# A change to a kernel

A Trainium2 kernel in raw Bass. Each change is traced through the code before it is run; then its result is given, and at the end why.

## The inputs

The reference program's inputs, by name, type and shape:

~~~text
x: float32 [32, 64, 256]
cond_1024: float32 [32, 256]
L0_cond_W_q: float32 [256, 256]
L0_cond_b_q: float32 [256]
L0_cond_W_kv: float32 [256, 512]
L0_cond_b_kv: float32 [512]
L0_cond_no_op_k: float32 [1, 16, 1, 16]
L0_cond_no_op_v: float32 [1, 16, 1, 16]
L0_cond_W_proj: float32 [256, 256]
L0_cond_b_proj: float32 [256]
L0_ffn_router_w: float32 [256, 8]
L0_ffn_router_b: float32 [8]
L0_ffn_w1: float32 [8, 256, 1024]
L0_ffn_b1: float32 [8, 1024]
L0_ffn_w2: float32 [8, 1024, 256]
L0_ffn_b2: float32 [8, 256]
L1_cond_gate_w: float32 [768, 4]
L1_cond_gate_b: float32 [4]
L1_cond_time_w: float32 [256, 8]
L1_cond_time_b: float32 [8]
L1_cond_ew1: float32 [4, 256, 1024]
L1_cond_eb1: float32 [4, 1024]
L1_cond_ew2: float32 [4, 1024, 256]
L1_cond_eb2: float32 [4, 256]
L1_cond_sw1: float32 [256, 1024]
L1_cond_sb1: float32 [1024]
L1_cond_sw2: float32 [1024, 256]
L1_cond_sb2: float32 [256]
L1_ffn_Wr: float32 [256, 8]
L1_ffn_br: float32 [8]
L1_ffn_W1: float32 [8, 256, 1024]
L1_ffn_b1: float32 [8, 1024]
L1_ffn_W2: float32 [8, 1024, 256]
L1_ffn_b2: float32 [8, 256]
L2_cond_Wx: float32 [256, 256]
L2_cond_Wh: float32 [256, 256]
L2_cond_b: float32 [256]
L2_ffn_Wr: float32 [256, 8]
L2_ffn_W1: float32 [8, 256, 1024]
L2_ffn_b1: float32 [8, 1024]
L2_ffn_W2: float32 [8, 1024, 256]
L2_ffn_b2: float32 [8, 256]
L3_cond_w_q: float32 [256, 256]
L3_cond_b_q: float32 [256]
L3_cond_w_k: float32 [256, 256]
L3_cond_b_k: float32 [256]
L3_cond_w_v: float32 [256, 256]
L3_cond_b_v: float32 [256]
L3_cond_w_o: float32 [256, 256]
L3_cond_b_o: float32 [256]
L3_cond_w_f1: float32 [256, 1024]
L3_cond_b_f1: float32 [1024]
L3_cond_w_f2: float32 [1024, 256]
L3_cond_b_f2: float32 [256]
L3_cond_w_ada: float32 [256, 1536]
L3_cond_b_ada: float32 [1536]
L3_ffn_w_gate: float32 [704, 256]
L3_ffn_w_up: float32 [704, 256]
L3_ffn_w_down: float32 [256, 704]
~~~

## The kernel

This version passes the check below. Parts that the changes do not touch are left out, as marked.

~~~python
from collections import namedtuple
from contextlib import ExitStack
from itertools import accumulate
import numpy as np
import concourse.bass as bass
from concourse import mybir
ALU = mybir.AluOpType
ACT = mybir.ActivationFunctionType
F32 = mybir.dt.float32
BF16 = mybir.dt.bfloat16
I32 = mybir.dt.int32
U32 = mybir.dt.uint32
AX = mybir.AxisListType
P = 128
B = 32
S = 64
D = 256
N = B * S
NT = N // P
# ... lines 20 to 22 left out
BLK = 512
# ... lines 24 to 34 left out
class Sems:
# ... lines 36 to 40 left out
    def of_pool_dma(self, name):
        return self.kept.enter_context(self.nc.semaphore(name))
# ... lines 43 to 61 left out
def setup_phase(nc, sem, st, x, cond):
    loaded, const0, const1 = sem("setup_loaded"), sem("setup_const0"), sem("setup_const1")
    turned, kept = sem("setup_turned"), sem("setup_kept")
    with nc.sbuf_tensor("cond_rows", [B, D], F32) as cond_rows, \
            nc.psum_tensor("cond_ps", [P, KC, B], F32) as cond_ps, nc.Block() as block:
# ... lines 67 to 72 left out
        def _(pool):
            pool.memset(st.ident[:, :], 0.0).then_inc(const0, 1)
# ... lines 75 to 77 left out
            pool.affine_select(out=st.ident[:, :], in_=st.ident[:, :], compare_op=ALU.not_equal, fill=1.0,
# ... lines 79 to 82 left out
        def _(pe):
            pe.wait_ge(loaded, 16)
            pe.wait_ge(const1, 2)
            for c in range(KC):
                last = pe.transpose(cond_ps[:, c, :], cond_rows[:, c * P:(c + 1) * P], st.ident[0:B, 0:B])
# ... lines 88 to 93 left out
def turn_phase(nc, sem, st, tag, src, dst):
    turned, kept = sem(tag + "_turned"), sem(tag + "_kept")
    with nc.psum_tensor(tag + "_ps", [P, 8, 4, P], F32) as ps, nc.Block() as block:
        @block.tensor
        def _(pe):
            for g in range(KC * NB):
                c, b = g // NB, g % NB
                for j in range(TPB):
                    last = pe.transpose(ps[:, g, j, :], src[:, b * TPB + j, c * P:(c + 1) * P], st.ident[:, :])
# ... lines 103 to 117 left out
def l0_cond_phase(nc, sem, st, srcT, dstT, W_q, b_q, W_kv, b_kv, no_op_k, no_op_v, W_proj, b_proj):
    J, G, HH = NB, 4, H // KC
    R = P
    with ExitStack() as mem:
# ... lines 122 to 172 left out
        def _(pe):
            pe.wait_ge(rows_in, 80)
            pe.transpose(k_ps[:, 384:384 + 6 * KC], rows[:, :], st.ident[0:6 * KC, 0:6 * KC]).then_inc(rows_turned, 1)
            pe.wait_ge(wkv_in, 16)
            pe.wait_ge(vec_kept, 1)
            for i in range(2 * KC):
                for k in range(KC):
                    last = pe.matmul(k_ps[:, i * B:(i + 1) * B], wkv[:, k, i * P:(i + 1) * P], st.condT[:, k, :], start=(k == 0),
                                     stop=(k == KC - 1), skip_group_check=True)
            last.then_inc(kv_made, 1)
            pe.wait_ge(wq_in, 16)
            for c in range(KC):
                for k in range(KC):
                    last = pe.transpose(u_ps[:, c, k * P:(k + 1) * P], wq[:, k, c * P:(c + 1) * P], st.ident[:, :])
# ... lines 187 to 189 left out
            for k in range(KC):
                for c in range(KC):
                    last = pe.matmul(s_ps[:, k, c * D:(c + 1) * D], wqT[:, c, k * P:(k + 1) * P], dk[:, c, :], start=True, stop=True,
                                     skip_group_check=True)
                last.then_inc(toward_made, 1)
            pe.wait_ge(toward_kept, 1)
            for c in range(KC):
                last = pe.matmul(s_ps[0:1, 0, c * D:(c + 1) * D], vec[:, c:c + 1], dk[:, c, :], start=True, stop=True,
                                 skip_group_check=True)
# ... lines 199 to 201 left out
            for i in range(KC):
                for c in range(KC):
                    last = pe.matmul(k_ps[:, 256 + i:257 + i], wp[:, c, i * P:(i + 1) * P], vec[:, 4 * KC + c:4 * KC + c + 1],
                                     start=(c == 0), stop=(c == KC - 1), skip_group_check=True)
            last.then_inc(const_made, 1)
            def spread(j):
# ... lines 208 to 210 left out
                for c in range(KC):
                    last = pe.matmul(u_ps[:, 0, :], dv[:, c, j * R:(j + 1) * R], wp[:, c, :], start=(c == 0), stop=(c == KC - 1),
                                     skip_group_check=True)
                last.then_inc(values_made, 1)
            def score(j):
# ... lines 216 to 220 left out
                for k in range(KC):
                    for g in range(G):
                        pe.matmul(s_ps[g * 32:(g + 1) * 32, j % 2, 0:R], toward[:, k, at(g)], srcT[:, k, tokens(g)], start=(k == 0),
                                  stop=False, skip_group_check=True)
                for g in range(G):
                    last = pe.matmul(s_ps[g * 32:(g + 1) * 32, j % 2, 0:R], offset[:, at(g)], st.ones[:, :], start=False, stop=True,
                                     skip_group_check=True)
                last.then_inc(scored, 1)
            def project(j):
# ... lines 230 to 233 left out
                for c in range(KC):
                    for g in range(G):
                        rows_g = slice(g * 32, (g + 1) * 32)
                        last = pe.matmul(o_ps[:, g, c * R:(c + 1) * R], values[rows_g, j, c * P:(c + 1) * P], part[rows_g, j, :],
                                         start=True, stop=True, skip_group_check=True)
# ... lines 239 to 303 left out
                dve.tensor_scalar(e[:, 1, j, :], s_ps[:, j % 2, 0:R], 0.0, None, ALU.min).then_inc(parted, 1)
            def weigh(j):
                dve.wait_ge(exped, j + 1)
                dve.tensor_tensor(den[:, j, :], e[:, 0, j, :], e[:, 1, j, :], ALU.add).then_inc(summed, 1)
                dve.wait_ge(summed, j + 1)
                dve.reciprocal(den[:, j, :], den[:, j, :]).then_inc(inverted, 1)
                dve.tensor_tensor(part[:, j, :].rearrange("p (a s) -> p a s", a=2), e[:, 1, j, :].rearrange("p (a s) -> p a s", a=2),
                                  bc(twin[:, :], 2, S), ALU.mult).then_inc(weighed, 1)
                dve.wait_ge(inverted, j + 1)
                dve.wait_ge(weighed, j + 1)
                dve.tensor_tensor(part[:, j, :], part[:, j, :], den[:, j, :], ALU.mult).then_inc(masked, 1)
            split(0)
            for j in range(J):
                if j + 1 < J:
                    split(j + 1)
                weigh(j)
# ... lines 320 to 325 stand in the diff
    return ins
ROW = D + 8
PADS = BLK
NS = PADS // P
FOUND = P // 4
F16 = mybir.dt.float16
class DispatchConstants:
    def __init__(self, nc, sem, mem, tag, padded):
        sb = lambda name, shape, dt=F32: mem.enter_context(nc.sbuf_tensor(f"{tag}_{name}", shape, dt))
        self.zero = sb("zero", [P, NS, ROW]) if padded else None
        self.notfirst, self.tile = sb("notfirst", [P, E8, NT]), sb("tile", [P, E8, NT])
        self.places = sb("places", [P, P, NT], F16)
        self.grouped = sb("grouped", [P, FOUND, E8, NT], BF16)
        self.pad, self.first = sb("pad", [P, 16])[:, 0:NS], sb("first", [P, 16])
        self.cleared, self.made = sem(tag + "_cleared"), sem(tag + "_consts_made")
        self.count = 7 if padded else 6
# ... lines 342 to 353 left out
def dispatch_phase(nc, sem, st, tag, srcT, rows, sums, raw, consts, first_expert, ada=None):
# ... lines 355 to 357 left out
    with ExitStack() as mem:
# ... lines 359 to 367 left out
        pos_ps = mem.enter_context(nc.psum_tensor(tag + "_pos_ps", [P, 512], F32))
        found_ps = mem.enter_context(nc.psum_tensor(tag + "_found_ps", [P, 512], F32))
        row_ps = mem.enter_context(nc.psum_tensor(tag + "_row_ps", [P, 512], F32))
# ... lines 371 to 393 left out
        def _(pe):
            pe.wait_ge(mask_in, 1)
            pe.matmul(pos_ps[:, 0:NT * E8], st.tri[:, :], flat(st.mask[:, :, :]), start=True, stop=False)
            pe.matmul(pos_ps[:, 0:NT * E8], st.ones[:, :], flat(prior[:, :, :]), start=False, stop=True).then_inc(pos_made, 1)
            for g in range(NT // 2):
                if g >= 4:
                    pe.wait_ge(kept, g - 3)
                for i in range(2):
                    for c in range(KC):
                        last = pe.transpose(t_ps[:, g % 4, i, c * P:(c + 1) * P], srcT[:, c, (2 * g + i) * P:(2 * g + i + 1) * P],
                                            st.ident[:, :])
                last.then_inc(turned, 1)
            first_expert.turn_bias(pe, st, row_ps[:, 256:256 + E8 * FC])
            pe.wait_ge(grouped_made, 1)
            for e in range(0, E8, 2):
                pe.wait_ge(hot_made, e + 2)
                for t in range(NT):
                    for i in (e, e + 1):
                        g, m = i % G, i // G
# ... lines 413 to 418 stand in the diff
            last.then_inc(rows_made, 1)
        @block.scalar
        def _(act):
            act.activation(tok[:, :, D:ROW], st.gates[:, :, :], ACT.Copy).then_inc(gates_in, 1)
            for g in range(NT // 2):
                act.wait_ge(turned, g + 1)
                act.activation(tok[:, 2 * g:2 * g + 2, 0:D], t_ps[:, g % 4, :, :], ACT.Copy).then_inc(kept, 1)
            first_expert.keep_bias(act, row_ps[:, 256:256 + E8 * FC])
            first_expert.second_bias_high(act)
            first_expert.w1_high(act, raw, 0)
            first_expert.w1_high(act, raw, 1)
            first_expert.second_bias_pair(act)
            act.wait_ge(found_made, 1)
            act.activation(found[:, :, :], found_ps[:, 0:E8 // G * P].rearrange("p (m n) -> p m n", n=P), ACT.Copy).then_inc(found_kept, 1)
        @block.vector
        def _(dve):
# ... lines 435 to 440 left out
            link(dve.tensor_tensor(flat(key[:, :, :]), pos_ps[:, 0:NT * E8], flat(st.mask[:, :, :]), ALU.mult))
# ... lines 442 to 461 left out
            got = row_ps[:, 0:E8 * C].rearrange("p (e c) -> p e c", c=C)[:, :, 0:3 * NS].rearrange("p e (j k) -> p e j k", k=3)
# ... lines 463 to 487 left out
class FirstExpert:
# ... lines 489 to 503 left out
    def turn_bias(self, pe, st, ps):
        pe.wait_ge(self.b_in, 16)
        pe.transpose(ps, st.b1rows[:, :], st.ident[0:E8 * FC, 0:E8 * FC]).then_inc(self.b_turned, 1)
# ... lines 507 to 532 left out
def routed_moe_phase(nc, sem, st, tag, rows, sums, slots, raw, func, weights, first_expert, res_in, following):
# ... lines 534 to 545 left out
    HB = 4
    order_of = lambda e: range(J) if e + 1 < E8 else tile_order
    with ExitStack() as mem:
# ... lines 549 to 555 left out
        h_ps = mem.enter_context(nc.psum_tensor(tag + "_h_ps", [P, HB, 512], F32))
        y_ps = mem.enter_context(nc.psum_tensor(tag + "_y_ps", [P, 2, 2, D], F32))
        x_ps = mem.enter_context(nc.psum_tensor(tag + "_x_ps", [P, KC, 512], F32))
# ... lines 559 to 590 left out
        def _(pe):
            def turn(e):
                if e >= 1:
                    pe.wait_ge(x_ready, e)
                for j, (a, r) in enumerate(tiles):
                    pe.wait_ge(gathered[(e % 3) * J + j], 16 * (e // 3 + 1))
                    for k in range(KC):
                        last = pe.transpose(x_ps[:, k, a:a + r], taken[0:r, e % 3, j, k * P:(k + 1) * P], st.ident[0:r, 0:r])
                last.then_inc(x_turned, 1)
            def up(e):
                pe.wait_ge(x_ready, e + 1)
                pe.wait_ge(w1_split, 2 * (e + 1))
                for f in range(FC):
# ... lines 604 to 606 left out
                    for k in range(KC):
                        last = split_products(pe, h_ps[:, f % HB, 0:slots], [w[:, k, f * P:(f + 1) * P] for w in w1s[e % 2]],
                                              [x[:, k, :] for x in xs], k == 0, k == KC - 1)
                    last.then_inc(up_done, 1)
            def down(e):
# ... lines 612 to 616 left out
                for j, (_, r) in enumerate(tiles):
                    pe.matmul(y_ps[0:r, j // 2, j % 2, :], two_ones[:, 0:r], b2_pair[:, e * D:(e + 1) * D],
                              start=(j % 2 == 0), stop=False, skip_group_check=True)
                def products(f, j):
                    a, r = tiles[j]
                    for i, (h, w) in enumerate(((0, 0), (0, 1), (1, 0))):
                        last = pe.matmul(y_ps[0:r, j // 2, j % 2, :], hs[h][:, f, a:a + r], w2s[e % 2][w][:, f, :],
                                         start=False, stop=(f == FC - 1 and i == 2), skip_group_check=True)
                    return last
                if e + 1 < E8:
                    for f in range(FC):
                        pe.wait_ge(h_ready, e * FC + f + 1)
                        for j in range(J):
                            last = products(f, j)
                    last.then_inc(y_done, 1)
                else:
                    for i, j in enumerate(tile_order):
                        if i >= 2:
                            pe.wait_ge(scaled, e * J + i - 1)
                        for f in range(FC):
                            if i == 0:
# ... lines 638 to 649 stand in the diff
            def rows_hi(e):
                act.wait_ge(x_turned, e + 1)
                act.activation(xs[0][:, :, :], x_ps[:, :, 0:slots], ACT.Copy).then_inc(x_hi, 1)
            rows_hi(0)
            for e in range(E8):
                for f in range(FC):
                    n = e * FC + f
                    act.wait_ge(up_done, n + 1)
                    act.activation(hs[0][:, f, :], h_ps[:, f % HB, 0:slots], func, bias=b1T[:, n:n + 1])
                    if n >= HB:
                        act.wait_ge(h_ready, n - HB + 1)
                    act.activation(hf[:, f % HB, :], h_ps[:, f % HB, 0:slots], func,
                                   bias=b1T[:, n:n + 1]).then_inc(act_done, 1)
                if e + 1 < E8:
                    rows_hi(e + 1)
            following.prepare(act, st, b1T[:, 0:1])
# ... lines 666 to 726 left out
class State:
    def __init__(self, nc, stack, sem):
# ... lines 729 to 732 left out
        self.ident = sb("ident", [P, P])
# ... lines 734 to 754 left out
class Router:
    def __init__(self, nc, sem, mem, tag, biased, weights):
# ... lines 757 to 763 left out
        self.ps = mem.enter_context(nc.psum_tensor(tag + "_ps", [P, 512], F32))
# ... lines 765 to 767 left out
        self.pos_ps = mem.enter_context(nc.psum_tensor(tag + "_pos_ps", [P, 512], F32))
# ... lines 769 to 774 left out
    def make_products(self, pe, srcT):
        pe.wait_ge(self.w_in, 16)
        for k in range(KC):
            for g in range(NB):
                last = pe.matmul(self.products_ps[g * GC:(g + 1) * GC, :], self.w[:, k, :], srcT[:, k, g * BLK:(g + 1) * BLK],
                                 start=(k == 0), stop=(k == KC - 1), skip_group_check=True)
# ... lines 781 to 784 left out
    def turn_products(self, pe, st):
        pe.wait_ge(self.products_kept, 1)
        for j in range(TPB):
            last = pe.transpose(self.ps[:, j * P:(j + 1) * P], self.logitsT[:, j * P:(j + 1) * P], st.ident[:, :])
# ... lines 789 to 819 left out
    def prefix(self, pe, st, mask, prior, nth):
        flat = lambda ap: ap.rearrange("p e t -> p (e t)")
        pe.wait_ge(self.mask_made, nth)
        pe.matmul(self.pos_ps[:, 0:NT * E8], st.tri[:, :], flat(mask), start=True, stop=False)
        pe.matmul(self.pos_ps[:, 0:NT * E8], st.ones[:, :], flat(prior), start=False, stop=True).then_inc(self.pos_made, 1)
    def pos(self):
        return self.pos_ps[:, 0:NT * E8].rearrange("p (e t) -> p e t", t=NT)
# ... lines 827 to 836 left out
        before = sb("before", [P, E8, E8])
# ... lines 838 to 886 left out
def l2_router_phase(nc, sem, st, srcT, accT, wanted, consts):
    BITS = 30
    WAYS = 3
    STEPS = BITS // 2
    with ExitStack() as mem:
# ... lines 892 to 901 left out
        part, cand, count, room = (sb(x, [P, n]) for x, n in (("part", WAYS), ("cand", WAYS), ("count", E8), ("room", E8)))
# ... lines 903 to 924 left out
        def _(pe):
# ... lines 926 to 928 left out
            pe.transpose(t_ps[:, 0:P], r.g[:, :, :].rearrange("p t e -> p (t e)"), st.ident[:, :]).then_inc(turned, 1)
            pe.wait_ge(same_made, 1)
            for i in range(STEPS):
# ... lines 932 to 934 left out
                if i < NT // 2:
                    if i >= 3:
                        pe.wait_ge(rows_kept, i - 2)
                    for j in range(2):
                        for c in range(KC):
                            last = pe.transpose(rows_ps[:, i % 3, j, c * P:(c + 1) * P],
                                                accT[:, c, (2 * i + j) * P:(2 * i + j + 1) * P], st.ident[:, :])
                    last.then_inc(rows_turned, 1)
            pe.wait_ge(levelled, 1)
            pe.transpose(t_ps[:, P:2 * P], levels[:, :], st.ident[:, :]).then_inc(spread, 1)
# ... lines 945 to 958 left out
        def _(dve):
# ... lines 960 to 999 left out
            link(dve.tensor_scalar(room[:, :], cnt_ps[:, 0:E8], -1.0, float(CHOSEN) + 0.5, ALU.mult, ALU.add))
            r.prefix_inputs(dve, link, mask[:, :, :], notfirst[:, :, :], running[:, :, :], prior[:, :, :])
            dve.wait_ge(r.pos_made, 1)
            link(dve.tensor_tensor(running[:, :, :], r.pos(), bc(room[:, :], 2, NT), ALU.is_lt))
# ... lines 1004 to 1006 left out
class L1CondSmall:
# ... lines 1008 to 1015 left out
    def prepare(self, act, st, spare):
        act.activation(self.act_cond[:, :, :], st.condT[:, :, :], ACT.Silu)
        act.activation(spare, st.ones[:, 0:1], ACT.Gelu_apprx_tanh)
# ... lines 1019 to 1035 left out
def l1_cond_phase(nc, sem, st, srcT, accT, w1s, w2s, small, back, ew1, ew2, next_w1, next_w2, next_small):
    HB = 4
    UNITS = NB + ROUTED
    B1, B2 = 0, (E4 + 1) * FC
    with ExitStack() as mem:
# ... lines 1041 to 1055 left out
        above, equal, before = sb("above", [B, E4, E4]), sb("equal", [B, E4, E4]), sb("before", [B, E4, E4])
# ... lines 1057 to 1065 left out
        h_ps = mem.enter_context(nc.psum_tensor("c1_h_ps", [P, HB, BLK], F32))
        y_ps = mem.enter_context(nc.psum_tensor("c1_y_ps", [P, 2, KC, BLK], F32))
        ps, spread_ps = y_ps[:, 1, :, :], y_ps[:, 0, 1, :]
# ... lines 1069 to 1122 left out
        def _(pe):
            def turn(b):
# ... lines 1125 to 1127 left out
                for c in range(KC):
                    for j in range(TPB):
                        last = pe.transpose(y_ps[:, b % 2, c, j * P:(j + 1) * P], st.res[:, b * TPB + j, c * P:(c + 1) * P],
                                            st.ident[:, :])
                last.then_inc(rows_turned, 1)
            def up(u, between=()):
# ... lines 1134 to 1137 left out
                for f in range(FC):
# ... lines 1139 to 1141 left out
                    for k in range(KC):
                        last = split_products(pe, h_ps[:, f % HB, :], [w[:, k, f * P:(f + 1) * P] for w in w1s[i % 2]],
# ... lines 1144 to 1161 left out
            def turn_biases():
                pe.wait_ge(b_in, 64)
                n = (E4 + 1) * (FC + KC)
                pe.transpose(h_ps[:, HB - 1, 0:n], st.b1rows[0:n, :], st.ident[0:n, 0:n]).then_inc(b_turned, 1)
# ... lines 1166 to 1173 left out
                pe.wait_ge(agg_done, 1)
                for a in range(3):
                    for k in range(KC):
                        pe.matmul(ps[0:B, 1, 0:E4], agg[:, a, k, :], gw[:, a, k, :], start=(a + k == 0), stop=False)
                pe.matmul(ps[0:B, 1, 0:E4], st.ones[0:1, 0:B], gb[:, :], start=False, stop=True).then_inc(made, 1)
            def count_chosen():
                pe.wait_ge(selected, 1)
                pe.matmul(ps[:, 0, 0:E4], st.ones[0:B, :], chosen[:, :], start=True, stop=True, skip_group_check=True)
                pe.matmul(ps[0:B, 0, E4:2 * E4], st.tri[0:B, 0:B], chosen[:, :], start=False, stop=True,
                          skip_group_check=True).then_inc(counted, 1)
            def spread_list():
                pe.wait_ge(listed, 1)
                pe.wait_ge(y_free, 1)
                for e in range(E4):
                    last = pe.matmul(spread_ps[:, 0:2 * ROUTED * SLOTS], st.ones[0:B, :], hot[:, e, :, :].rearrange("b w s -> b (w s)"),
                                     start=(e == 0), stop=(e == E4 - 1))
# ... lines 1190 to 1195 stand in the diff
            up(1, {4: count_chosen})
            pe.wait_ge(counts_kept, 1)
            down(1)
            up(2, {2: spread_list})
            pe.wait_ge(columns_set, 1)
            down(2)
            for u in range(3, UNITS):
                up(u)
                down(u)
        @block.scalar
        def _(act):
            act.wait_ge(b_turned, 1)
            act.activation(bT[:, :], h_ps[:, HB - 1, 0:(E4 + 1) * (FC + KC)], ACT.Copy).then_inc(b_kept, 1)
            act.wait_ge(rows_turned, 1)
            act.activation(xs[0][0][:, :, :], y_ps[:, 0, :, :], ACT.Copy).then_inc(x_hi, 1)
# ... lines 1211 to 1241 left out
            for u in range(UNITS):
                b = bias(u)
                for f in range(FC):
                    n = u * FC + f
                    act.wait_ge(up_done, n + 1)
                    act.activation(hs[0][:, f, :], h_ps[:, f % HB, :], ACT.Gelu_apprx_tanh, bias=b[:, f:f + 1])
                    if n >= HB:
                        act.wait_ge(h_ready, n - HB + 1)
                    act.activation(hf[:, f % HB, :], h_ps[:, f % HB, :], ACT.Gelu_apprx_tanh, bias=b[:, f:f + 1]).then_inc(act_done, 1)
# ... lines 1251 to 1434 left out
def l1_ffn_phase(nc, sem, st, srcT, accT, w1s, w2s, small, W1, W2, later, recurrence):
    STEPS, THRESH = 25, 1e-9
    MIDS = 3
    HB = 4
# ... lines 1439 to 1441 left out
    with ExitStack() as mem:
# ... lines 1443 to 1463 left out
        h_ps = mem.enter_context(nc.psum_tensor("m1_h_ps", [P, HB, BLK], F32))
        y_ps = mem.enter_context(nc.psum_tensor("m1_y_ps", [P, 2, KC, BLK], F32))
# ... lines 1466 to 1511 left out
        def _(pe):
            def up(u):
# ... lines 1514 to 1518 left out
                for f in range(FC):
# ... lines 1520 to 1522 left out
                    for k in range(KC):
                        last = split_products(pe, h_ps[:, f % HB, :], [w[:, k, f * P:(f + 1) * P] for w in w1s[e % 2]],
# ... lines 1525 to 1528 left out
            def turn_logits():
                pe.wait_ge(products_kept, 1)
                for j in range(TPB):
                    last = pe.transpose(l_ps[:, j * P:(j + 1) * P], logitsT[:, j * P:(j + 1) * P], st.ident[:, :])
# ... lines 1533 to 1550 left out
            pe.transpose(h_ps[:, HB - 1, 0:E8 * FC], st.b1rows[:, :], st.ident[0:E8 * FC, 0:E8 * FC])
            pe.transpose(h_ps[:, HB - 1, E8 * FC:E8 * (FC + KC)], b2rows[:, :], st.ident[0:E8 * KC, 0:E8 * KC]).then_inc(b_turned, 1)
            pe.wait_ge(wr_in, 16)
            for k in range(KC):
                for g in range(NB):
                    last = pe.matmul(lT_ps[g * GC:(g + 1) * GC, :], wr[:, k, :], srcT[:, k, blk(g)], start=(k == 0),
                                     stop=(k == KC - 1), skip_group_check=True)
            last.then_inc(products_made, 1)
            pe.wait_ge(b_kept, 2)
            for u in range(UNITS):
# ... lines 1561 to 1563 left out
                if u == NB - 1:
                    pe.wait_ge(gates_set, 1)
                    pe.wait_ge(y_kept, KEPT)
                    pe.transpose(t_ps, gates[:, :, :].rearrange("p t e -> p (t e)"), st.ident[:, :]).then_inc(gates_turned, 1)
# ... lines 1568 to 1570 left out
        def _(act):
# ... lines 1572 to 1575 left out
            act.activation(bT[:, :], h_ps[:, HB - 1, 0:E8 * FC], ACT.Copy).then_inc(b_kept, 1)
            act.activation(b2T[:, :], h_ps[:, HB - 1, E8 * FC:E8 * (FC + KC)], ACT.Copy).then_inc(b_kept, 1)
# ... lines 1578 to 1580 left out
            for u in range(UNITS):
                for f in range(FC):
# ... lines 1583 to 1585 left out
                    act.activation(hs[0][:, f, :], h_ps[:, f % HB, :], ACT.Relu, bias=bT[:, at:at + 1])
                    if n >= HB:
                        act.wait_ge(h_ready, n - HB + 1)
                    act.activation(hf[:, f % HB, :], h_ps[:, f % HB, :], ACT.Relu, bias=bT[:, at:at + 1]).then_inc(act_done, 1)
# ... lines 1590 to 1748 left out
class QuantWeights:
# ... lines 1750 to 1752 left out
    def __init__(self, sem, room, w_gate, w_up, w_down, kept_gu, kept_dn):
# ... lines 1754 to 1756 left out
        self.x = room[:, 0:n]
        self.m = room[:, n:n + nb * QB].rearrange("p (b q) -> p b q", q=QB)
        self.scale, self.inv = (room[:, n + nb * QB + i * nb:n + nb * QB + (i + 1) * nb] for i in range(2))
# ... lines 1760 to 1822 left out
class TurnWeights:
    FIRST_STEP = 10
    BANKS = 4
# ... lines 1826 to 1832 left out
    def open_banks(self, nc, mem):
        self.ps = mem.enter_context(nc.psum_tensor("tw_ps", [P, self.BANKS, 4, P], F32))
# ... lines 1835 to 1842 left out
    def turn_steps(self, pe, st):
        for n, (what, c, lo, hi) in enumerate(self.turns()):
# ... lines 1845 to 1847 left out
            for j in range(lo, hi):
                to = self.ps[:, n % self.BANKS, j - lo, :]
                if what == "gu":
                    last = pe.transpose(to, self.gu[:, j, c * P:(c + 1) * P], st.ident[:, :])
                else:
                    rows = hidden_rows(j)
                    last = pe.transpose(to[0:rows], self.dn[:, c, j * P:j * P + rows], st.ident[:, :])
# ... lines 1855 to 1857 left out
    def keep_steps(self, act):
        for n, (what, c, lo, hi) in enumerate(self.turns()):
# ... lines 1860 to 1862 left out
            bank = self.ps[:, n % self.BANKS, :, :]
            if what == "gu":
                last = act.activation(self.guT[:, c, lo * P:hi * P].rearrange("p (a b) -> p a b", b=P), bank[:, 0:hi - lo, :], ACT.Copy)
            elif hi < HC:
                last = act.activation(self.dT[:, lo:hi, c * P:(c + 1) * P], bank[:, 0:hi - lo, :], ACT.Copy)
            else:
                act.wait_ge(self.cleared, 1)
                act.activation(self.dT[:, lo:HC - 1, c * P:(c + 1) * P], bank[:, 0:HC - 1 - lo, :], ACT.Copy)
                last = act.activation(self.dT[0:LAST_ROWS, HC - 1, c * P:(c + 1) * P], bank[0:LAST_ROWS, HC - 1 - lo, :], ACT.Copy)
# ... lines 1872 to 1878 left out
class RecurrenceWeights:
    def __init__(self, sem, room, Wx, Wh, b):
        self.Wx, self.Wh, self.b = Wx, Wh, b
        n = KC * D
        self.wx, self.wh = (room[:, i * n:(i + 1) * n].rearrange("p (c n) -> p c n", c=KC) for i in range(2))
        self.bias, self.ones = room[:, 2 * n:2 * n + D], room[:, 2 * n + D:2 * n + D + B]
# ... lines 1885 to 1894 left out
def l2_cond_phase(nc, sem, st, srcT, dstT, weights, wanted, kept_gu, kept_dn, turned_gu, turned_dn):
    G, C = 4, P // 4
    with ExitStack() as mem:
# ... lines 1898 to 1918 left out
        def _(pe):
            def inputs(s):
                for g in range(G):
                    pe.matmul(sums[g * C:(g + 1) * C, s % 2, 0:KC * C], ones[:, :], slices(bias[:, :], g), start=True, stop=False,
                              skip_group_check=True)
                for k in range(KC):
                    for g in range(G):
                        pe.matmul(sums[g * C:(g + 1) * C, s % 2, 0:KC * C], src[:, k, :, s], slices(wx[:, k, :], g), start=False,
                                  stop=False, skip_group_check=True)
            def recur(s):
                for k in range(KC):
                    for g in range(G):
                        last = pe.matmul(sums[g * C:(g + 1) * C, s % 2, 0:KC * C],
                                         st.condT[:, k, :] if s == 0 else dst[:, k, :, s - 1], slices(wh[:, k, :], g), start=False,
                                         stop=(k == KC - 1), skip_group_check=True)
# ... lines 1934 to 1965 left out
HALF = NT // 2
# ... lines 1967 to 1978 left out
class Modulation:
# ... lines 1980 to 1987 left out
    def open_banks(self, nc, mem):
        sb = lambda name, shape: mem.enter_context(nc.sbuf_tensor("ada_" + name, shape, F32))
        self.w, self.b, self.b1 = sb("w", [P, KC, ADA]), sb("b", [1, ADA]), sb("b1", [1, ADA])
        self.ps = mem.enter_context(nc.psum_tensor("ada_ps", [P, 3, 512], F32))
# ... lines 1992 to 2014 left out
class FirstModulations:
# ... lines 2016 to 2020 left out
    def prepare(self, act, st, spare):
# ... lines 2022 to 2044 left out
def last_stage(sem, st, src, res, out, turned_gu, turned_dn, room, free):
# ... lines 2046 to 2048 left out
    guT, dT = room.weights[:, 0:KC * GU].rearrange("p (c n) -> p c n", c=KC), room.down.rearrange("p (j d) -> p j d", j=HC)
# ... lines 2050 to 2052 left out
    xq, x_m, x_scale, x_inv = parts(room.x, 4 * D, 2 * D, 2 * D // QB, 2 * D // QB)
    silu, up, hid, h_m, h_scale, h_inv = parts(room.hidden, 4 * HID, 4 * HID, 2 * HID, 2 * HID, 2 * HID // QB, 2 * HID // QB)
    xq = xq.rearrange("p (i t d) -> p i t d", i=2, t=2)
    silu, up = (ap.rearrange("p (i t h) -> p i t h", i=2, t=2) for ap in (silu, up))
    hq = room.hq[:, 0:4 * HID].rearrange("p (i t h) -> p i t h", i=2, t=2)
    xT, hT = room.xT.rearrange("p (i c q) -> p i c q", i=2, c=KC), room.hT[:, 0:2 * HC * P].rearrange("p (i j q) -> p i j q", i=2, j=HC)
    y = room.y.rearrange("p (i t d) -> p i t d", i=YB, t=2)
    half = HID // 2
    in_bank = lambda b: room.ps[:, b, :].rearrange("p (a b) -> p a b", b=P)
    g_ps, x_ps, h_ps, y_ps = room.ps[:, 2:6, :], in_bank(6), (in_bank(7), in_bank(0)), room.ps[:, 1, :]
    names = ("gu_in dn_in x_quanted x_turned x_kept gu_made silu_kept up_kept hid_made h_quanted "
             "h_turned h_kept y_made y_kept y_done chain").split()
    (gu_in, dn_in, x_quanted, x_turned, x_kept, gu_made, silu_kept, up_kept, hid_made, h_quanted,
     h_turned, h_kept, y_made, y_kept, y_done, chain) = (sem("f_" + x) for x in names)
    stored = [sem(f"f_stored{i}") for i in range(YB)]
    out_rows = out.rearrange("(t i a) s d -> t (a s) i d", a=2, i=2)
    def sync(sp):
        sp.wait_ge(*free.down)
        sp.dma_start(room.down, turned_dn).then_inc(dn_in, 16)
        sp.wait_ge(*free.weights)
        sp.dma_start(room.weights[:, 0:KC * GU], turned_gu).then_inc(gu_in, 16)
        for p in range(PAIRS):
            sp.wait_ge(y_done, p + 1)
# ... lines 2076 to 2081 stand in the diff
            if t >= 1:
                pe.wait_ge(x_kept, t)
            for k in range(KC):
                last = pe.transpose(x_ps[:, k, :], xq[:, t // 2 % 2, t % 2, k * P:(k + 1) * P], st.ident[:, :])
            last.then_inc(x_turned, 1)
        def gate_up(t):
            pe.wait_ge(x_kept, t + 1)
            if t >= 1:
                pe.wait_ge(silu_kept, t)
                pe.wait_ge(up_kept, t)
            for i in range(4):
                for k in range(KC):
                    last = pe.matmul(g_ps[:, i, 0:half], xT[:, t % 2, k, :], guT[:, k, i * half:(i + 1) * half],
                                     start=(k == 0), stop=(k == KC - 1))
            last.then_inc(gu_made, 1)
        def turn_hidden(t):
# ... lines 2098 to 2100 left out
            for j in range(HC):
                last = pe.transpose(h_ps[j // 4][0:rows_of(j), j % 4, :], hq[:, t // 2 % 2, t % 2, j * P:j * P + rows_of(j)],
                                    st.ident[:, :])
            last.then_inc(h_turned, 1)
        def down(t):
            pe.wait_ge(h_kept, t + 1)
            if t >= 1:
                pe.wait_ge(y_kept, t)
            for j in range(HC):
                r = rows_of(j)
                last = pe.matmul(y_ps[:, 0:D], hT[0:r, t % 2, j, :], dT[0:r, j, :], start=(j == 0), stop=(j == HC - 1))
            last.then_inc(y_made, 1)
        def rest():
            pe.wait_ge(gu_in, 16)
            pe.wait_ge(dn_in, 16)
            for i in range(NT + LAG):
                if i == LAG:
                    pe.wait_ge(*free.y_banks)
# ... lines 2119 to 2126 stand in the diff
        return turn_in, rest
    def scalar(act):
        def keep_in(t):
            if t == 0:
                act.wait_ge(*free.xT)
            act.wait_ge(x_turned, t + 1)
            if t >= 2:
                act.wait_ge(gu_made, t - 1)
            act.activation(xT[:, t % 2, :, :], x_ps[:, 0:KC, :], ACT.Copy).then_inc(x_kept, 1)
        def keep_gate_up(t):
            act.wait_ge(gu_made, t + 1)
            if t >= 4:
                act.wait_ge(hid_made, t // 2 - 1)
            act.activation(silu[:, t // 2 % 2, t % 2, :].rearrange("p (a b) -> p a b", a=2), g_ps[:, 0:2, 0:half],
                           ACT.Silu).then_inc(silu_kept, 1)
            act.activation(up[:, t // 2 % 2, t % 2, :].rearrange("p (a b) -> p a b", a=2), g_ps[:, 2:4, 0:half],
                           ACT.Copy).then_inc(up_kept, 1)
        def keep_hidden(t):
# ... lines 2145 to 2147 left out
            act.activation(hT[:, t % 2, 0:4, :], h_ps[0], ACT.Copy)
            act.activation(hT[:, t % 2, 4, :], h_ps[1][:, 0, :], ACT.Copy)
            act.activation(hT[0:last_rows, t % 2, 5, :], h_ps[1][0:last_rows, 1, :], ACT.Copy).then_inc(h_kept, 1)
# ... lines 2151 to 2437 left out
def l3_phase(nc, sem, st, x, back, first_mods, dst, w, ada_rows, out, turned_gu, turned_dn):
# ... lines 2439 to 2444 left out
    with ExitStack() as mem:
# ... lines 2446 to 2457 left out
        n2x, n, c, f, s, lnc, nv2, nv, fac = (sb(a, [P, NT]) for a in "n2x n c f s lnc nv2 nv fac".split())
        xn = sb("xn", [P, 2, D])
        trash, sq_qkv, sq_o = sb("trash", [P, 2, 512]), sb("sq_qkv", [P, 3 * D]), sb("sq_o", [P, 2, D])
        qkv_T, wo_T = sb("qkv_T", [P, 2, KC, P]), sb("wo_T", [P, 2, KC, P])
        f1_T = qkv_T
        nh, fh, tot3, n3, f3 = sb("nh", [P, NT, 3 * H]), sb("fh", [P, NT, 3 * H]), sb("tot3", [P, NT, 3]), sb("n3", [P, NT, 3]), sb("f3", [P, NT, 3])
        parity = sb("parity", [P, 16])[:, 0:2]
        kT, qT, v1, e = sb("kT", [P, 2, KC, P]), sb("qT", [P, 2, KC, 2, P]), sb("v1", [P, 3, H, HD + 1]), sb("e", [P, 2, 4, KC, 2, S])
        f2_T = qT[:, :, :, :, :].rearrange("p i c j q -> p i (c j) q")
        den, oh2, oh, fo = (sb(a, [P, NT, H]) for a in ("den", "oh2", "oh", "fo"))
        tot, no, fac_o = (sb(a, [P, NT]) for a in ("tot", "no", "fac_o"))
        nu2, nu, fu, n2z, nz, xz, th, fy, y2, xy2, a1, a2, dn = (
            sb("m_" + a, [P, NT]) for a in "nu2 nu fu n2z nz xz th fy y2 xy2 a1 a2 dn".split())
        prod = sb("prod", [P, 2, D])
        part = sq_qkv[:, 0:2 * D].rearrange("p (i d) -> p i d", i=2)
# ... lines 2473 to 2478 stand in the diff
        stats_done, n2_done, n_rooted, log_in, log_out, var_in, s_rooted, normed, v_done, nv_rooted = (
            sem("l3_" + a) for a in "stats_done n2_done n_rooted log_in log_out var_in s_rooted normed v_done nv_rooted".split())
        q_turned, q_kept, q_made, q_out, q_sq, q_summed, h_tot, nh_rooted, n3_rooted, h_done = (
            sem("l3_" + a) for a in "q_turned q_kept q_made q_out q_sq q_summed h_tot nh_rooted n3_rooted h_done".split())
        c0, a_turned, k_kept, q_masked, v_kept, scored, exped, weighed, o_kept, o_sq, o_summed, o_len, oh_rooted, o_tot, no_rooted, a_done = (
            sem("l3_" + a) for a in ("c0 a_turned k_kept q_masked v_kept scored exped weighed o_kept o_sq o_summed o_len oh_rooted "
                                     "o_tot no_rooted a_done").split())
        wo_turned, wo_kept, wo_made, u_done, nu_rooted = (sem("l3_" + a) for a in "wo_turned wo_kept wo_made u_done nu_rooted".split())
        z_done, dots, nz_rooted, thin, tanhed, weights_done, parted, moved = (
            sem("l3_" + a) for a in "z_done dots nz_rooted thin tanhed weights_done parted moved".split())
        f_turned, f_kept, f_made, hid_done, nf_in, nf_rooted = (
            sem("l3_" + a) for a in "f_turned f_kept f_made hid_done nf_in nf_rooted".split())
        g_turned, g_kept, g_made, y_done = (sem("l3_" + a) for a in "g_turned g_kept g_made y_done".split())
        class Squares:
            def __init__(self):
# ... lines 2494 to 2506 left out
        room = Room(weights=mod[:, :, :, :].rearrange("p i c n -> p (i c n)"), down=w_qkv[:, :, :].rearrange("p c n -> p (c n)"),
# ... lines 2508 to 2512 left out
        ffn = last_stage(sem, st, dst, st.res, out, turned_gu, turned_dn, room, free)
# ... lines 2514 to 2552 left out
                gate(c_)
            ffn.sync(sp)
        @block.gpsimd
        def _(pool):
            pool.iota(parity[:, 0:1], pattern=[[0, 1]], base=0, channel_multiplier=1,
                      allow_small_or_imprecise_dtypes=True).then_inc(c0, 1)
            pool.memset(v1[:, :, :, HD], 1.0).then_inc(c0, 1)
        @block.tensor
        def _(pe):
            def qkv_turn(t):
                pe.wait_ge(v_done, t + 1)
                if t >= 2:
                    pe.wait_ge(q_kept, t - 1 if t < HALF else t)
                for k in range(KC):
                    last = pe.transpose(ps[:, qkv_turn_bank(t), k * P:(k + 1) * P], v[:, t, k * P:(k + 1) * P], st.ident[:, :])
                last.then_inc(q_turned, 1)
# ... lines 2569 to 2574 stand in the diff
                if 2 <= t < HALF:
                    pe.wait_ge(q_out, qkv_before(t - 2) + p + 1)
                if t >= HALF and (t, p) != (HALF, 0):
                    pe.wait_ge(q_out, qkv_before(t) + p)
                for k in range(KC):
                    last = pe.matmul(ps[:, qkv_bank(t, p), 0:z - a], qkv_T[:, t % 2, k, :], w_qkv[:, k, a:z],
# ... lines 2581 to 2586 stand in the diff
                    pe.wait_ge(q_masked, KC * t)
                for i in range(2 * KC):
# ... lines 2589 to 2594 stand in the diff
                    pe.wait_ge(exped, t)
                for a in range(2):
                    for c_ in range(KC):
                        for g in range(4):
                            rows = slice(32 * g, 32 * g + 32)
                            last = pe.matmul(
                                ps[a * S:(a + 1) * S, S_BANK + g, c_ * P:(c_ + 1) * P].rearrange("p (j q) -> p j q", j=2),
                                kT[rows, t % 2, c_, a * S:(a + 1) * S], qT[rows, t % 2, c_, :, a * S:(a + 1) * S],
# ... lines 2603 to 2608 stand in the diff
                    pe.wait_ge(o_kept, t)
                for h in range(H):
                    c_, g, j = h // 8, (h % 8) // 2, h % 2
                    for a in range(2):
                        rows = slice(a * S, (a + 1) * S)
                        last = pe.matmul(ps[rows, O_BANK, h * (HD + 1):(h + 1) * (HD + 1)], e[rows, t % 2, g, c_, j, :],
# ... lines 2615 to 2620 stand in the diff
                else:
                    pe.wait_ge(wo_kept, t)
                for k in range(KC):
                    last = pe.transpose(ps[:, 0, k * P:(k + 1) * P], v[:, t, k * P:(k + 1) * P], st.ident[:, :])
                last.then_inc(wo_turned, 1)
            def wo(t):
                pe.wait_ge(wo_kept, t + 1)
                if t == 0:
                    pe.wait_ge(wo_in, 32)
                    pe.wait_ge(q_out, qkv_before(NT))
                else:
                    pe.wait_ge(u_done, t)
                for k in range(KC):
                    last = pe.matmul(ps[:, 1, 0:D], wo_T[:, t % 2, k, :], w_o[:, k, :], start=(k == 0), stop=(k == KC - 1))
                last.then_inc(wo_made, 1)
            def f1_turn(t):
# ... lines 2637 to 2646 left out
                for k in range(KC):
                    last = pe.transpose(ps[:, 6 + t % 2, k * P:(k + 1) * P], v[:, t, k * P:(k + 1) * P], st.ident[:, :])
# ... lines 2649 to 2654 left out
                    pe.wait_ge(exped, NT)
                if t >= 2:
                    pe.wait_ge(hid_done, 2 * (t - 2) + p + 1)
                for k in range(KC):
                    last = pe.matmul(ps[:, 2 + 2 * (t % 2) + p, :], f1_T[:, t % 2, k, :], w_f1[:, k, p * 512:(p + 1) * 512],
                                     start=(k == 0), stop=(k == KC - 1))
                last.then_inc(f_made, 1)
            def f2_turn(ti):
                t, i = ti
                pe.wait_ge(hid_done, 2 * t + i + 1)
                pe.wait_ge(f_kept, HALF if t < HALF else NT)
                if t >= 1:
                    pe.wait_ge(g_kept, 2 * (t - 1) + i + 1)
                for k in range(4):
                    last = pe.transpose(ps[:, 6 + i, k * P:(k + 1) * P], hid[:, t % HALF, (4 * i + k) * P:(4 * i + k + 1) * P],
                                        st.ident[:, :])
# ... lines 2671 to 2676 stand in the diff
                        pe.wait_ge(f2_in, 32)
                        pe.wait_ge(wo_kept, NT)
                    elif t == 1:
                        pe.wait_ge(u_done, NT)
                    else:
                        pe.wait_ge(y_done, t - 1)
                for k in range(4):
# ... lines 2684 to 2690 stand in the diff
                if stage in stages:
                    stages[stage](i)
            last_rest()
        @block.scalar
        def _(act):
            square = Squares()
            def norm_len(h):
                act.wait_ge(n2_done, h + 1)
                act.activation(half(n, h), half(n2x, h), ACT.Sqrt).then_inc(n_rooted, 1)
            def norm_log(h):
                act.wait_ge(log_in, h + 1)
                act.activation(half(lnc, h), half(lnc, h), ACT.Ln).then_inc(log_out, 1)
            def norm_var(h):
                act.wait_ge(var_in, h + 1)
                act.activation(half(s, h), half(s, h), ACT.Sqrt).then_inc(s_rooted, 1)
            def norm(m):
# ... lines 2707 to 2741 left out
            def weigh(t):
# ... lines 2743 to 2745 left out
                o = ps[:, O_BANK, 0:H * (HD + 1)].rearrange("p (h d) -> p h d", d=HD + 1)
# ... lines 2747 to 2760 left out
            def wo(t):
                act.wait_ge(u_done, t + 1)
# ... lines 2763 to 2814 left out
        def _(dve):
# ... lines 2816 to 2949 left out
            def wo(t):
# ... lines 2951 to 2953 left out
                dve.scalar_tensor_tensor(out=u[:, t, :], in0=ps[:, 1, 0:D], scalar=fac_o[:, t:t + 1], in1=b_o[:, :], op0=ALU.mult,
                                         op1=ALU.add).then_inc(u_done, 1)
# ... lines 2956 to 3050 left out
def adaln_ffn_4_layers(nc, a, out):
    with ExitStack() as stack:
        sem = Sems(nc)
        st = State(nc, stack, sem)
        w = lambda prefix, *names: [a[prefix + n] for n in names]
        spare = st.cT2[:, :, :].rearrange("p c (t d) -> p (c t) d", d=D)
# ... lines 3057 to 3101 left out
        l3_phase(nc, sem, st, st.res, back, first_mods, spare, dict(zip(names, w("L3_cond_", *names))), ada_rows, out, turned_gu, turned_dn)
# ... lines 3103 to 3119 left out
~~~

## The check

Each version is built for the chip and then run in the instruction-level simulator with its race detector on. The run must end, and the outputs must be finite and agree with the reference within bounds. A version can fail by a data race, a semaphore race, a deadlock, NaN or inf, wrong values, a read of memory that it has not written, or a refusal by the build. The simulator fills memory that was never written with NaN and refuses most reads of bytes that still belong to an earlier tile.

## Change 1, to the kernel above

~~~diff
--- before.py
+++ after.py
@@ -320,6 +320,9 @@
 def to_rows(vec4):
     return vec4.rearrange("a h b d -> (a h b d)").partition_broadcast(P)
 F32R = mybir.dt.float32r
+def bridge(pe, st, spare, n):
+    for _ in range(n):
+        pe.matmul(spare, st.ident[:, :], st.ident[:, :], start=True, stop=True, skip_group_check=True)
 def split_products(pe, out, lhs, rhs, first, last):
     for i, (a, b) in enumerate(((0, 0), (0, 1), (1, 0))):
         ins = pe.matmul(out, lhs[a], rhs[b], start=(first and i == 0), stop=(last and i == 2))
@@ -413,6 +416,7 @@
                         last = pe.matmul(found_ps[g * C:(g + 1) * C, m * P:(m + 1) * P], grouped[:, :, i, t], hot[:, i, :, t],
                                          start=(t == 0), stop=(t == NT - 1), skip_group_check=True)
             last.then_inc(found_made, 1)
+            bridge(pe, st, row_ps[:, 3 * P:4 * P], 16)
             pe.wait_ge(found_kept, 1)
             for m in range(E8 // G):
                 last = pe.transpose(row_ps[:, m * P:(m + 1) * P], found[:, m, :], st.ident[:, :])
@@ -638,12 +642,15 @@
                                 pe.wait_ge(h_ready, e * FC + f + 1)
                             last = products(f, j)
                         last.then_inc(y_done, 1)
+            bridge(pe, st, h_ps[:, 0, 0:P], 14)
             turn(0)
+            bridge(pe, st, h_ps[:, 0, 0:P], 4)
             for e in range(E8):
                 up(e)
                 if e + 1 < E8:
                     turn(e + 1)
                 down(e)
+            bridge(pe, st, h_ps[:, 0, 0:P], 30)
         @block.scalar
         def _(act):
             act.wait_ge(b_kept, 1)
@@ -1190,6 +1197,7 @@
                 last.then_inc(spread, 1)
             turn_biases()
             turn(0)
+            bridge(pe, st, h_ps[:, 0, 0:P], 6)
             up(0, {1: lambda: turn(1), 3: lambda: turn(2), 5: lambda: turn(3)})
             down(0)
             gate_logits()
@@ -2076,6 +2084,7 @@
             sp.dma_start(out_rows[p], y[:, p % YB, :, :]).then_inc(stored[p % YB], 16)
         for i in range(YB):
             sp.wait_ge(stored[i], 16 * (PAIRS // YB))
+    spare = room.ps[:, 2, 3 * P:4 * P]
     def tensor(pe):
         def turn_in(t):
             pe.wait_ge(x_quanted, t // 2 + 1)
@@ -2119,8 +2128,10 @@
                 if i >= LAG:
                     turn_hidden(i - LAG)
                 if i < NT:
+                    bridge(pe, st, spare, 40 if i == 1 else 0)
                     gate_up(i)
                 if i + 1 < NT:
+                    bridge(pe, st, spare, 24 if i == 3 else 0)
                     turn_in(i + 1)
                 if i >= LAG:
                     down(i - LAG)
@@ -2473,6 +2484,7 @@
         nf2, nf, fac_h = sb("nf2", [P, 2, NT]), sb("nf", [P, NT]), sb("fac_h", [P, NT])
         ps = mem.enter_context(nc.psum_tensor("l3_ps", [P, 8, 512], F32))
         S_BANK, T_BANK, O_BANK = 2, 6, 7
+        spare = ps[:, 0, 3 * P:4 * P]
         mod_in, gate_in = ([sem(f"l3_{a}{i}") for i in range(2)] for a in ("mod_in", "gate_in"))
         qkv_in, wo_in, f1_in, f2_in = (sem("l3_" + a) for a in "qkv_in wo_in f1_in f2_in".split())
         chain, squared = sem("l3_chain"), sem("l3_squared")
@@ -2569,6 +2581,8 @@
             def qkv_part(tp):
                 t, p = tp
                 a, z = QKV_PARTS(t)[p]
+                if (t, p) == (HALF, 0):
+                    bridge(pe, st, spare, 18)
                 pe.wait_ge(q_kept, t + 1)
                 if t == 0 and p == 0:
                     pe.wait_ge(qkv_in, 96)
@@ -2581,6 +2595,7 @@
                                      start=(k == 0), stop=(k == KC - 1))
                 last.then_inc(q_made, 1)
             def attn_turn(t):
+                bridge(pe, st, spare, before_turn.get(t, 0))
                 pe.wait_ge(h_done, t + 1)
                 if t >= 1:
                     pe.wait_ge(k_kept, t)
@@ -2589,6 +2604,7 @@
                     last = pe.transpose(ps[:, T_BANK, i * P:(i + 1) * P], qkv[:, t % RING, i * P:(i + 1) * P], st.ident[:, :])
                 last.then_inc(a_turned, 1)
             def score(t):
+                bridge(pe, st, spare, before_score.get(t, 0))
                 pe.wait_ge(k_kept, t + 1)
                 pe.wait_ge(q_masked, KC * (t + 1))
                 if t >= 1:
@@ -2603,6 +2619,7 @@
                                 start=(c_ == 0), stop=True, skip_group_check=True)
                 last.then_inc(scored, 1)
             def weigh(t):
+                bridge(pe, st, spare, before_weigh.get(t, 0))
                 pe.wait_ge(exped, t + 1)
                 pe.wait_ge(v_kept, t + 1)
                 if t >= 1:
@@ -2615,6 +2632,7 @@
                                          v1[rows, t % 3, h, :], start=(h == 0), stop=True, skip_group_check=True)
                 last.then_inc(weighed, 1)
             def wo_turn(t):
+                bridge(pe, st, spare, before_wo_turn.get(t, 0))
                 pe.wait_ge(a_done, t + 1)
                 if t == 0:
                     pe.wait_ge(q_kept, NT)
@@ -2671,6 +2689,8 @@
                 last.then_inc(g_turned, 1)
             def f2(ti):
                 t, i = ti
+                if (t, i) == (0, 0):
+                    bridge(pe, st, spare, 32)
                 pe.wait_ge(g_kept, 2 * t + i + 1)
                 if i == 0:
                     if t == 0:
@@ -2684,7 +2704,12 @@
                     last = pe.matmul(ps[:, t % 2, 0:D], f2_T[:, i, k, :], w_f2[:, 4 * i + k, :],
                                      start=(i == 0 and k == 0), stop=(i == 1 and k == 3))
                 last.then_inc(g_made, 1)
+            before_turn = {1: 3, HALF: 26, HALF + 1: 3}
+            before_score = {t: 2 for t in range(HALF + 4, NT)} | {1: 4, HALF + 1: 4}
+            before_weigh = {t: 2 for t in range(HALF + 3, NT)} | {HALF - 1: 4}
+            before_wo_turn = {0: 3, 1: 2, HALF + 1: 6}
             last_in, last_rest = ffn.tensor(pe)
+            bridge(pe, st, spare, 24)
             stages = dict(qkv_turn=qkv_turn, qkv=qkv_part, attn_turn=attn_turn, score=score, weigh=weigh, wo_turn=wo_turn, wo=wo,
                           f1_turn=f1_turn, f1=f1, f2_turn=f2_turn, f2=f2, last_in=last_in)
             for stage, i in l3_order():
~~~

### Trace

1. The hunks, in order.
 - New helper `bridge(pe, st, spare, n)`: n matmuls `ident x ident` into `spare`, start and stop set, no wait and no increment.
 - Dispatch: 16 into `row_ps[:, 384:512]`, between `found_made` and the wait on `found_kept`.
 - Routed MoE: 14, 4 and 30 into `h_ps[:, 0, 0:128]`, before and after `turn(0)` and after the loop.
 - `l1_cond_phase`: 6 into `h_ps[:, 0, 0:128]` after `turn(0)`.
 - `last_stage`: `spare = room.ps[:, 2, 384:512]`; 40 before `gate_up(1)`, 24 before `turn_in(4)`.
 - `l3_phase`: `spare = ps[:, 0, 384:512]`, with bridges ahead of the waits of `qkv_part`, `attn_turn`, `score`, `weigh`, `wo_turn` and `f2`, and 24 before the stages. No semaphore count changes.

2. Operand check. `st.ident` is `[P, P]` float32, written by GpSimd with `const0` and `affine_select` in the setup phase and already used by transposes in later phases. Lhs is 128x128, rhs 128x128, output 128 fp32 columns within one 2 KiB bank. TensorE writes PSUM, legal. Identity times identity is finite. No shape problem.

3. Deadlock question: can an added matmul block? It waits on nothing and increments nothing, so every existing semaphore reaches the same values. For the same reason no semaphore race is added. Closed by the two-line body of `bridge`.

4. Accumulation question: `start=True` clears the written bits of the whole bank on all four quadrants (the Trainium skill's PSUM page). Is any group open in a bridged bank? In dispatch the found matmuls are in `found_ps`, another bank. In `last_stage`, `gate_up(0)` closed with `stop=(k == KC - 1)`, and the bridge is outside its loops. In `f2`, the group over i=0 and i=1 lives in bank t%2; the bridge runs only at (0, 0), before the first product. No partial sum is lost at these places.

5. MoE trips. The bridges before and after `turn(0)` come ahead of `up(0)`, the first printed writer of `h_ps[:, 0]`. After the loop, the last `down(7)` waited `h_ready` at e * FC + f + 1 for each f. ACT's `hf` copy increments `act_done` after both reads of `h_ps[:, f % HB]`; the `h_ready` producer is left out, but it must follow `act_done` for `hs` to be right. The final 30 therefore meet an idle bank 0. The later `following.prepare` does not use `h_ps` in its printed lines.

6. `l1_cond_phase`: `turn_biases` uses bank HB - 1 = 3 of `h_ps`; the bridge uses bank 0. ACT reads `h_ps[:, 3, ...]` for `bT`. Different banks; `up(0)` later overwrites bank 0 with start set. This place is clean.

7. Dispatch. `first_expert.turn_bias` wrote `row_ps[:, 256:256 + E8*FC]` and ACT's `keep_bias` reads it. The original next write to `row_ps` stood behind `found_kept`, which ACT raises after `keep_bias`. The 16 bridges stand before that wait. The PE has passed `grouped_made` and `hot_made`, whose producers are partly left out; whether they follow `keep_bias` is not visible. The order here is open in the printed lines.

8. `last_stage`, i = 0. `gate_up(0)` writes `g_ps = room.ps[:, 2:6, :]`, columns 0:half in banks 2, 3, 4, 5, then increments `gu_made` to 1. ACT's `keep_gate_up(0)` waits `gu_made` >= 1 and reads `g_ps[:, 0:2, 0:half]`, banks 2 and 3, as Silu; only its completion raises `silu_kept` to 1.

9. Meanwhile the PE runs `turn_in(1)`, whose printed waits are `x_quanted` >= 1 and `x_kept` >= 1. `x_kept` = 1 comes from `keep_in(0)`, which was already needed by `gate_up(0)`. Neither wait implies `silu_kept` >= 1. At i = 1 come 40 bridge matmuls into bank 2. The wait `pe.wait_ge(silu_kept, t)` with t = 1 is inside `gate_up(1)`, after them.

10. Question: could `turn_hidden` or `down` on the PE supply that order? They run only for i >= LAG and start with tile 0. If LAG is 1, `turn_hidden(0)` would precede the bridge at i = 1. The existence of two-tile quantisation (`t // 2`) makes LAG = 1 impossible without a stall, since hidden pair 0 needs tiles 0 and 1. So nothing orders ACT's read of bank 2 before the 40 writes.

11. The i = 3 case. `gate_up(3)` writes banks 2 to 5 and raises `gu_made` to 4. The very next PE instructions are the 24 bridges into bank 2, while ACT's `keep_gate_up(3)` is released by that same increment to read bank 2. Between these two nothing printed or unprinted can wait: `gate_up` ends in the increment and the bridge is the next statement. LAG does not matter here.

12. Do disjoint columns close it? The bridge has columns 384:512 and ACT reads 0:half, so with half at most 384 the bytes do not overlap and the values survive by bytes. The PSUM page states that a TensorE write and a ScalarE read in one bank and quadrant collide even on disjoint columns, and that the guard must be by bank and quadrant. Both accesses span all 128 partitions, so all four quadrants are shared.

13. Does the passing code treat banks that way? In `l0_cond_phase` the PE waits `vec_kept` before writing `k_ps[:, 0:...]` although the earlier transpose filled columns from 384. `score` puts each row tile g in its own bank `S_BANK + g`. The original keeps a reader and the next writer of a printed bank apart by waits.

14. `l3_phase`, bank 0. `before_wo_turn[1] = 2` puts writes ahead of `wo_kept` >= 1, with ACT possibly reading `ps[:, 0, 0:256]` of tile 0. The order from `l3_order()` is left out, as is `qkv_bank`, so whether `qkv_part` results also lie there is not settled. Same type of exposure as step 11, less certain.

15. Weighing. No hang, space, operand or NaN fault appears, and the bytes look disjoint. Step 11 is an unordered TensorE write against a ScalarE read of bank 2 on every schedule, with steps 9, 7 and 14 alike. The forecast is a PSUM bank conflict reported as a race; the doubt left is whether the detector counts accesses in one bank with disjoint columns.

Verdict before the run: it fails with a data race (chance of passing: 42 in 100).

### Result

The version failed with a data race.

~~~text
PsumBankConflict: PSUM bank conflict (core 0): PE WRITE(d0_row_ps) and the earlier Activation READ(d0_row_ps) both use PSUM bank 6, partitions 0-31, and nothing orders them: the earlier instruction is Activation instruction #39 and engine PE is only synchronized with Activation instructions through #34.
Prior Instruction I-818 : ACT Activation wait:S[e0_first_b_turned]>=1 out=[dt.float32@e0_b1T_set:[[64, 128], [1, 64]]] in=[dt.float32@d0_row_ps_set+256:[[512, 128], [1, 64]], 0, 1, 0] func=ActivationFunctionType.Copy  update:S[e0_first_b_kept]++1
Current Instruction I-779 :  PE Matmult out=[dt.float32@d0_row_ps_set+384:[[512, 128], [1, 128]]] in=[dt.float32@ident_set:[[128, 128], [1, 128]], dt.float32@ident_set:[[128, 128], [1, 128]]] start_tensor_calc=True stop_tensor_calc=True tile_size=(128, 128) tile_position=(0, 0) 
~~~

## Trying a fix

Step 7 left this place open. The message's PE WRITE, I-779 at `d0_row_ps_set+384`, is a dispatch bridge; Activation #39, I-818 at `+256`, is `keep_bias`, while PE is synchronized only through #34. Bridges need idle banks. Steps 8 to 14 show the same slip in `last_stage` and `l3_phase`.

~~~diff
--- before.py
+++ after.py
@@ -417,5 +417,5 @@
                                          start=(t == 0), stop=(t == NT - 1), skip_group_check=True)
             last.then_inc(found_made, 1)
-            bridge(pe, st, row_ps[:, 3 * P:4 * P], 16)
+            bridge(pe, st, pos_ps[:, 3 * P:4 * P], 16)
             pe.wait_ge(found_kept, 1)
             for m in range(E8 // G):
@@ -2085,5 +2085,5 @@
         for i in range(YB):
             sp.wait_ge(stored[i], 16 * (PAIRS // YB))
-    spare = room.ps[:, 2, 3 * P:4 * P]
+    spare = room.ps[:, 6, 3 * P:4 * P]
     def tensor(pe):
         def turn_in(t):
@@ -2129,5 +2129,7 @@
                     turn_hidden(i - LAG)
                 if i < NT:
-                    bridge(pe, st, spare, 40 if i == 1 else 0)
+                    if i == 1:
+                        pe.wait_ge(x_kept, 2)
+                        bridge(pe, st, spare, 40)
                     gate_up(i)
                 if i + 1 < NT:
@@ -2582,7 +2584,7 @@
                 t, p = tp
                 a, z = QKV_PARTS(t)[p]
+                pe.wait_ge(q_kept, t + 1)
                 if (t, p) == (HALF, 0):
-                    bridge(pe, st, spare, 18)
-                pe.wait_ge(q_kept, t + 1)
+                    bridge(pe, st, ps[:, qkv_bank(t, p), 0:P], 18)
                 if t == 0 and p == 0:
                     pe.wait_ge(qkv_in, 96)
@@ -2596,5 +2598,8 @@
                 last.then_inc(q_made, 1)
             def attn_turn(t):
-                bridge(pe, st, spare, before_turn.get(t, 0))
+                if t in before_turn:
+                    pe.wait_ge(k_kept, t)
+                    pe.wait_ge(q_masked, KC * t)
+                    bridge(pe, st, ps[:, T_BANK, 3 * P:4 * P], before_turn[t])
                 pe.wait_ge(h_done, t + 1)
                 if t >= 1:
@@ -2605,5 +2610,7 @@
                 last.then_inc(a_turned, 1)
             def score(t):
-                bridge(pe, st, spare, before_score.get(t, 0))
+                if t in before_score:
+                    pe.wait_ge(exped, t)
+                    bridge(pe, st, ps[:, S_BANK, 3 * P:4 * P], before_score[t])
                 pe.wait_ge(k_kept, t + 1)
                 pe.wait_ge(q_masked, KC * (t + 1))
@@ -2620,5 +2627,7 @@
                 last.then_inc(scored, 1)
             def weigh(t):
-                bridge(pe, st, spare, before_weigh.get(t, 0))
+                if t in before_weigh:
+                    pe.wait_ge(o_kept, t)
+                    bridge(pe, st, ps[:, O_BANK, 3 * P:4 * P], before_weigh[t])
                 pe.wait_ge(exped, t + 1)
                 pe.wait_ge(v_kept, t + 1)
@@ -2633,5 +2642,10 @@
                 last.then_inc(weighed, 1)
             def wo_turn(t):
-                bridge(pe, st, spare, before_wo_turn.get(t, 0))
+                if t in before_wo_turn:
+                    if t == 0:
+                        pe.wait_ge(q_kept, NT)
+                    else:
+                        pe.wait_ge(wo_kept, t)
+                    bridge(pe, st, spare, before_wo_turn[t])
                 pe.wait_ge(a_done, t + 1)
                 if t == 0:
@@ -2691,4 +2705,5 @@
                 t, i = ti
                 if (t, i) == (0, 0):
+                    pe.wait_ge(wo_kept, NT)
                     bridge(pe, st, spare, 32)
                 pe.wait_ge(g_kept, 2 * t + i + 1)
~~~

`pos_ps` was read for `key`, from which the awaited `hot` likely descends, so its bank is idle at the dispatch bridge. In `last_stage`, `x_kept` frees bank 6 at both places. Each `l3_phase` stage now bridges its own destination bank behind that bank's guard; these waits already belong to the same stage, so no deadlock is added. The risk is a left-out reader guarded only by the data wait, chiefly in `weigh`, or a late reader of `pos_ps`. Chance of passing: 80 in 100.

The patched version passed the check.

The run confirms that the patched version is ordered; it was not run on a chip. The patch cures the reported fault, but the choice of `pos_ps` rested on a guess at the left-out link from `key` to `hot`. The bridges inside the `l3_phase` stages now start only after waits of their stage, and the 18 come after the `q_kept` wait, so some filling of waits is given up; the 24 before the stages still go into bank 0 with no wait of their own. The try's sentence "Steps 8 to 14 show the same slip" goes too far for `l3_phase`: step 14 left its places unsettled. The `last_stage` and `l3_phase` hunks were not tested alone.

## Why change 1 failed

The deciding rule comes from the message and from the Trainium skill's PSUM page: accesses by two engines must be ordered by bank and quadrant, so disjoint columns do not help. Before the change, the next `row_ps` writes, the transposes of `found`, stood behind `pe.wait_ge(found_kept, 1)`, and ACT raises `found_kept` after `keep_bias`.

On a chip, if the two overlap in time, the PSUM page gives `PSUM_COLLISION` and mostly wrong read data, here the bias. Whether they overlap was not run.

The trace in hindsight. The forecast of a data race was right. Step 11 decided it, with step 12 supplying the bank rule, but the pair it chose is in `last_stage`. The reported pair is the one step 7 found and left with "The order here is open in the printed lines". Step 15 then says "with steps 9, 7 and 14 alike", though steps 7 and 14 had each been left unsettled; the message settles step 7 as unordered. It also settles the doubt about disjoint columns.

Step 10 guessed at `LAG`, and step 14 rested on the left-out `l3_order()` and `qkv_bank`. Step 11 holds in the code: `gate_up(3)` is followed at once by 24 bridges into bank 2, which ACT reads. No run reported it; the patched version moves that spare to bank 6, which the `x_kept` wait in `gate_up(3)` has already freed. No run reported the places of step 14 either, so the patched version's pass does not show that they were at fault.

To carry over. When filler matmuls are added into spare columns of a PSUM bank, list every ScalarE or VectorE read or write in the same bank and 32-partition quadrants, whatever its columns. For each earlier one, find a PE wait before the filler that implies it has finished; for each later one, find what orders it after the filler. A wait placed just after the filler does not order the filler's writes after an earlier access.
